# A change to a kernel

A Trainium2 kernel in Tile for eight cores. Each change is traced through the code before it is run; then its result is given, and at the end why.

## The inputs

From the reference program:

~~~python
kernel_name = 'mk_hybrid_d1_jaxref_r8_1c411d'
~~~

The reference program's inputs, by name, type and shape, before any split over the cores:

~~~text
L0_attn_a_x: bfloat16 [16, 256, 128]
L0_attn_a_W_q: bfloat16 [128, 128]
L0_attn_a_W_k: bfloat16 [128, 128]
L0_attn_a_W_v: bfloat16 [128, 128]
L0_attn_b_qkv_w: bfloat16 [384, 128]
L0_attn_b_qkv_b: bfloat16 [384]
L0_attn_b_out_w: bfloat16 [128, 128]
L0_attn_b_out_b: bfloat16 [128]
L0_ffn_gate_w: bfloat16 [128, 8]
L0_ffn_gate_b: bfloat16 [8]
L0_ffn_sh_w1: bfloat16 [128, 512]
L0_ffn_sh_b1: bfloat16 [512]
L0_ffn_sh_w2: bfloat16 [512, 128]
L0_ffn_sh_b2: bfloat16 [128]
L0_ffn_ew1: bfloat16 [8, 128, 512]
L0_ffn_eb1: bfloat16 [8, 512]
L0_ffn_ew2: bfloat16 [8, 512, 128]
L0_ffn_eb2: bfloat16 [8, 128]
~~~

## The kernel

This version passes the check below. Parts that the changes do not touch are left out, as marked.

~~~python
from concourse import mybir
F32 = mybir.dt.float32
BF16 = mybir.dt.bfloat16
ALU = mybir.AluOpType
ACT = mybir.ActivationFunctionType
AX = mybir.AxisListType
EngineType = mybir.EngineType
def input_shard_spec():
    return {"L0_attn_a_x": (("core_a", "core_b", "hbm"), None, None)}
class Root:
    def __init__(self, make, slot=None, cap=0, psum=False):
        self.make, self.slot, self.cap, self.psum = make, slot, cap, psum
        self.tile = None
        self.writers, self.readers, self.users = [], [], 0
        self.avail = 0.0
        self.taken = False
        self.left = 0
        self.last = {}
    def get(self):
        if self.tile is None:
            self.tile = self.make()
        return self.tile
class View:
    def __init__(self, root, path=()):
        self.root, self.path = root, path
    def __getitem__(self, idx):
        return View(self.root, self.path + (("__getitem__", (idx,), {}),))
    def __getattr__(self, name):
        if name.startswith("_"):
            raise AttributeError(name)
        return lambda *a, **k: View(self.root, self.path + ((name, a, k),))
    def ap(self):
        v = self.root.get()
        for name, a, k in self.path:
            v = getattr(v, name)(*a, **k)
        return v
def ap_of(x):
    return x.ap() if isinstance(x, View) else x
class Op:
    def __init__(self, eng, cost, emit, reads, writes, cols=0.0, mode=None):
        self.mode = mode
        self.alt = None
        self.eng, self.cost, self.emit, self.cols = eng, cost, emit, cols
        self.roots = []
        for r in reads + writes:
            if r not in self.roots:
                self.roots.append(r)
        self.deps, self.succ, self.raw = {}, [], {}
        self.ndep = 0
        self.fin = 0.0
        self.ready = 0.0
LAT = {("PE", "PE"): 0, ("PE", "DVE"): 200, ("PE", "ACT"): 225, ("DVE", "PE"): 150, ("ACT", "PE"): 165,
       ("DVE", "ACT"): 135, ("ACT", "DVE"): 140, ("DVE", "DVE"): 125, ("ACT", "ACT"): 125,
       ("DVE", "POOL"): 140, ("POOL", "DVE"): 120, ("POOL", "POOL"): 125}
SAME = {"PE": 0, "DVE": 0, "ACT": 0, "POOL": 0, "COL": 0}
class Recorder:
    TICK = 3413.3
    BIAS = {"": -26625.0, "aa0": 61125.0, "aa1": -53125.0, "e0": 118875.0, "e1": -33500.0, "f00": 16125.0, "f01": 6125.0,
            "f10": 51625.0, "f11": 50750.0, "flags": 5375.0, "g00": 27125.0, "g01": -11000.0, "g10": 16875.0, "g11":
            47250.0, "p0": 175000.0, "p1": 76375.0, "prep": -39625.0, "prepb": 875.0, "q0": -6125.0, "q1": 13250.0, "r00":
            -43625.0, "r01": 72000.0, "r10": 78875.0, "r11": 81750.0, "t00": 8000.0, "t01": 4500.0, "t10": 78250.0, "t11":
            28125.0, "v0": 14625.0, "v1": -86625.0, "warm": -266250.0}
    ON = {"aT1": "A", "acc01": "D", "fill": 3, "gf0": "D", "gf1": "D", "kT0": "A", "nw01": "D", "pw10": "D", "pw11":
          "D", "py10": "m", "py11": "m", "qT0": "A", "qm10": "G", "qm31": "G", "qm40": "G", "qm41": "G", "qm51": "G",
          "qs11": "A", "v0": "A", "v1": "A", "w10": "A", "w11": "D", "w13": "A", "woT": "A", "wqkvT": "A", "xTa0": "D",
          "xTb10": "D", "xTb11": "D", "xTf00": "A", "xTf01": "A", "xTf11": "A", "xg000": "A", "xg001": "A", "xg011":
          "A", "xg110": "D"}
    def __init__(self):
        self.ops = []
        self.direct = False
        self.stage = ""
    def op(self, eng, cost, fn, reads, writes, cols=0.0, after=(), also=(), mode=None):
        reads = [v.root for v in reads if isinstance(v, View)]
        writes = [v.root for v in writes if isinstance(v, View)]
        if self.direct:
            fn()
            return None
        o = Op(eng, cost, fn, reads, writes, cols, mode)
        o.stage = self.stage
        def dep(p, raw):
            if p is o or p is None:
                return
            lat = LAT.get((p.eng, eng), 150) if (raw or p.eng != eng) else 0
            o.deps[p] = max(o.deps.get(p, 0), lat)
            o.raw[p] = o.raw.get(p, False) or raw
        for r in reads:
            for p in r.writers:
                dep(p, True)
        for r in writes:
            for p in r.writers + r.readers:
                dep(p, False)
        for p in after:
            dep(p, False)
        o.roots += [v.root for v in also]
        for r in reads:
            r.readers.append(o)
        for r in writes:
            r.writers.append(o)
        for r in o.roots:
            r.users += 1
        self.ops.append(o)
        return o
    def plan(self, start, phase, delta):
        ops = self.ops
        for o in ops:
# ... lines 106 to 121 left out
        mode = None
        cand = [o for o in ops if o.ndep == 0]
        order = []
# ... lines 125 to 178 left out
def kernel(tc, ins, outs):
    nc = tc.nc
    P = 128
    NB = 2
    NE = 9
    C = 64
    FORCE = 0
# ... lines 186 to 189 left out
    with st:
# ... lines 191 to 196 left out
        R = Recorder()
        serial = [0]
        def T(shape, dt, name):
            return cst.tile(shape, dt, name=name, tag=name)
        def CT(shape, dt, name, avail=0.0):
            t = T(shape, dt, name)
            r = Root(lambda: t)
            r.tile = t
            r.avail = avail
            return t, View(r)
        def S(shape, dt, name):
            if R.direct:
                return View(Root(lambda: fbk.tile(shape, dt, name="fb_" + name, tag="fb_" + name)))
            serial[0] += 1
            n = f"{name}_{serial[0]}"
            return View(Root(lambda: cst.tile(shape, dt, name=n, tag=n)))
        def RT(shape, dt, name):
            return View(Root(lambda: rot.tile(shape, dt, name=name, tag=name), slot="rot_" + name, cap=6))
        def PS(pool, shape, dt, name):
            p = {"h": ps_h, "o": ps_o, "m": ps_m}[pool]
            return View(Root(lambda: p.tile(shape, dt, name=name, tag=pool), slot=pool, cap=2, psum=True))
        def run(engine, meth, kw):
            return lambda: getattr(engine, meth)(**{k: ap_of(v) for k, v in kw.items()})
        def split(kw):
            w = [kw[k] for k in ("out", "accum_out") if k in kw]
            r = [v for k, v in kw.items() if k not in ("out", "accum_out")]
            return r, w
        def D(meth, cost, after=(), **kw):
            r, w = split(kw)
            return R.op("DVE", cost, run(nc.vector, meth, kw), r, w, after=after)
        def A(meth, cost, after=(), **kw):
            r, w = split(kw)
            return R.op("ACT", cost, run(nc.scalar, meth, kw), r, w, after=after)
        def G(meth, cost, after=(), **kw):
            r, w = split(kw)
            return R.op("POOL", cost, run(nc.gpsimd, meth, kw), r, w, after=after)
        def DG(key, first, cd, cg, meth, **kw):
            o = G(meth, cg, **kw) if R.ON.get(key, first) == "G" else D(meth, cd, **kw)
            if o:
                o.alt = (key, first, {"D": ("DVE", cd), "G": ("POOL", cg)})
            return o
        def CP(key, first, n, out, in_, bf=False):
            ca, cd = 51 + 0.833 * n, 64 + (0.525 if bf else 1.04) * n
            on = R.ON.get(key, first) == "A"
            o = A("copy", ca, out=out, in_=in_) if on else D("tensor_copy", cd, out=out, in_=in_)
            if o:
                o.alt = (key, first, {"D": ("DVE", cd), "A": ("ACT", ca)})
            return o
        def MM(dst, lhsT, rhs, n, start=True, stop=True, rows=128, cost=None, after=(), also=()):
            def fn():
                for v in also:
                    v.root.get()
                nc.tensor.matmul(ap_of(dst), lhsT=ap_of(lhsT), rhs=ap_of(rhs), start=start, stop=stop)
            return R.op("PE", max(27.0, n * 0.513) if cost is None else cost, fn, [lhsT, rhs], [dst], cols=n * rows / 128, after=after, also=also, mode=rows)
        def TR(dst, src, ident, n=128, cost=None, after=(), mode=128):
            def fn():
                nc.tensor.transpose(ap_of(dst), ap_of(src), ap_of(ident))
            return R.op("PE", n * 0.513 if cost is None else cost, fn, [src, ident], [dst], cols=n, after=after, mode=mode)
# ... lines 255 to 293 left out
        for e0 in (0, 2, 4, 6):
# ... lines 295 to 297 left out
        for e0 in (0, 4):
# ... lines 299 to 309 left out
        idbt, idb = CT([P, P], BF16, "idb", 1900)
# ... lines 311 to 314 left out
        mhalft, mhalf = CT([P, 8], F32, "mhalf")
# ... lines 316 to 328 left out
        nc.gpsimd.affine_select(out=mmatt[:], in_=idbt[:], compare_op=ALU.not_equal, fill=-1.0, base=-127,
                                pattern=[[0, P]], channel_multiplier=1)
        nc.gpsimd.memset(mmatt[:, 127:128], 0.0)
        utrit, utri = CT([P, P], BF16, "utri", 3900)
        nc.gpsimd.memset(utrit[:], 1.0)
        nc.gpsimd.affine_select(out=utrit[:], in_=utrit[:], compare_op=ALU.is_gt, fill=0.0, base=0,
                                pattern=[[1, P]], channel_multiplier=-1)
        iott, iot = CT([P, C, 8], BF16, "iot", 3900)
        nc.gpsimd.iota(iott[:], pattern=[[1, C], [0, 8]], base=1, channel_multiplier=0, allow_small_or_imprecise_dtypes=True)
        hmaskt, hmask = CT([P, 16], F32, "hmask", 4500)
        nc.gpsimd.memset(hmaskt[:], 1.0)
        nc.gpsimd.affine_select(out=hmaskt[:], in_=hmaskt[:], compare_op=ALU.is_ge, fill=0.0, base=0,
                                pattern=[[-8, 16]], channel_multiplier=1)
        nc.gpsimd.affine_select(out=hmaskt[:], in_=hmaskt[:], compare_op=ALU.is_ge, fill=0.0, base=7,
                                pattern=[[8, 16]], channel_multiplier=-1)
        hm8t, hm8 = CT([P, 8], F32, "hm8")
        D("tensor_tensor", 70, out=hm8[:], in0=hmask[:, 0:8], in1=hmask[:, 8:16], op=ALU.add)
        hm4t, hm4 = CT([P, 4], F32, "hm4")
        D("tensor_tensor", 70, out=hm4[:], in0=hm8[:, 0:4], in1=hm8[:, 4:8], op=ALU.add)
        e127t, e127 = CT([1, P], BF16, "e127")
        nc.vector.memset(e127t[:], 0.0)
        nc.vector.memset(e127t[:, 127:128], 1.0)
        xn_all, xq_all, va_all = {}, {}, {}
        for l in range(2):
            for b in range(NB):
                t, xn_all[l, b] = CT([P, 2, P], BF16, f"xnf{l}{b}")
                nc.vector.memset(t[:, :, 127:128], 1.0)
        for b in range(NB):
            t, xq_all[b] = CT([P, 2, P], BF16, f"xnq{b}")
            nc.vector.memset(t[:, :, 127:128], 1.0)
            t, va_all[b] = CT([P, 2, 16, 9], BF16, f"vaug{b}")
            nc.vector.memset(t[:, :, :, 8:9], 1.0)
        cntst, cnts = CT([1, 4, 16], F32, "cnts")
        denst, dens = CT([P, NB, 32], F32, "dens")
        FX = (272, 256)
        send, sendv = [], []
        for b in range(NB):
            t, v = CT([P, FX[b]], BF16, f"send{b}")
            send.append(t)
            sendv.append(v)
        every = [T([P, 8, FX[b]], BF16, f"every{b}") for b in range(NB)]
        resb = [sendv[b][:, 0:256].rearrange("p (t d) -> p t d", t=2) for b in range(NB)]
        nc.gpsimd.memset(send[0][:, 256:272], 0.0)
        _, waT = CT([P, 3, P], BF16, "waT")
        _, gwp = CT([P, 8], F32, "gwp")
        _, wqkvT = CT([P, 3, P], BF16, "wqkvT")
        _, woT = CT([P, P], BF16, "woT")
        cmatt, cmat = CT([P, P], BF16, "cmat")
        nidbt, nidb = CT([P, P], BF16, "nidb")
        def prep_attna():
            pw = PS("m", [P, 3, P], BF16, "pw")
            for i in (1, 0, 2):
                TR(pw[:, i, :], wa[i][:], idb[:])
            CP("waT", "D", 384, waT[:], pw[:], True)
        def prep_gate():
            D("tensor_scalar", 102, out=cmat[:], in0=idb[:], scalar1=-1.0 / P, scalar2=None, op0=ALU.add)
            ps = PS("m", [P, 8], F32, "pg")
            MM(ps[:], cmat[:], gw[:], 8)
            D("tensor_copy", 73, out=gwp[:], in_=ps[:])
        def prep_w1(e, eng):
            pw = PS("o", [P, 512], F32, "pw1")
            MM(pw[:], mmat[:], w1w[e][:, :], 512)
            CP(f"w1{e}", eng, 512, w1p[e][0:127, :], pw[0:127])
        def prep_attnb():
            D("tensor_scalar", 102, out=nidb[:], in0=idb[:], scalar1=-1.0, scalar2=None, op0=ALU.mult)
            w127 = S([P, 3, P], BF16, "w127")
            G("tensor_copy", 500, out=w127[:], in_=wqkv[:, :, 127:128].to_broadcast([P, 3, P]))
            ps = PS("m", [P, 3, P], F32, "pwb")
            for i in range(3):
                MM(ps[:, i, :], wqkv[:, i, :], idb[:], 128, True, False)
                MM(ps[:, i, :], w127[:, i, :], nidb[:], 128, False, False)
                MM(ps[:, i, :], e127[:], bqkv[:, i * P:(i + 1) * P], 128, False, True, rows=1)
            CP("wqkvT", "D", 384, wqkvT[:], ps[:])
            po = PS("m", [P, P], BF16, "pwo")
            TR(po[:], wo[:], idb[:])
            CP("woT", "D", 128, woT[:], po[:], True)
        def ln_stats(src, tag):
            stt = S([P, 2, 6], F32, tag + "st")
            mv = S([P, 2, 2], F32, tag + "mv")
            for t in range(2):
                D("bn_stats", 202, out=stt[:, t, :], in_=src[:, t, :])
            for t in range(2):
                D("bn_aggr", 75, out=mv[:, t, :], in_=stt[:, t, :])
            ve = S([P, 2], F32, tag + "ve")
            D("tensor_scalar", 70, out=ve[:], in0=mv[:, :, 1], scalar1=1e-5, scalar2=None, op0=ALU.add)
            rstd = S([P, 2], F32, tag + "rs")
            G("tensor_tensor", 664, out=rstd[:], in0=ve[:], in1=mhalf[:, 0:2], op=ALU.pow)
            return mv, rstd
        def normalize(dst, src, mv, rstd, n=P):
            for t in range(2):
                D("tensor_scalar", 257, out=dst[:, t, 0:n], in0=src[:, t, 0:n], scalar1=mv[:, t, 0:1],
                  scalar2=rstd[:, t:t + 1], op0=ALU.subtract, op1=ALU.mult)
        gelus, exps, hfirst, sfirst = [], [], [], []
        dumr, dumv = CT([1, 8], F32, "dumv")
        table = []
        def load_table(func, after):
            return A("activation", 1350, out=dumv[:], in_=mhalf[0:1, :], func=func, after=after)
        def gelu(out_, in_):
            gelus.append(A("activation", 904, out=out_, in_=in_, func=ACT.Gelu_apprx_tanh, after=table[-1:]))
        def attn_a(b):
            stt = S([P, 2, 6], F32, "ast")
            mv = S([P, 2, 2], F32, "amv")
            xc = S([P, 2, P], BF16, "xca")
            for t in range(2):
                D("bn_stats", 202, out=stt[:, t, :], in_=xb[b][:, t, :])
            for t in range(2):
                D("bn_aggr", 75, out=mv[:, t, :], in_=stt[:, t, :])
            for t in range(2):
                D("tensor_scalar", 163, out=xc[:, t, :], in0=xb[b][:, t, :], scalar1=mv[:, t, 0:1], scalar2=None, op0=ALU.subtract)
            pt = PS("m", [P, 2, P], BF16, "pt")
            for t in range(2):
                TR(pt[:, t, :], xc[:, t, :], idb[:])
            xT = S([P, 2, P], BF16, "xTa")
            CP(f"xTa{b}", "A", 256, xT[:], pt[:], True)
            ve = S([P, 2], F32, "ave")
            D("tensor_scalar", 70, out=ve[:], in0=mv[:, :, 1], scalar1=1e-5, scalar2=None, op0=ALU.add)
            pqkv = PS("h", [P, 2, 512], F32, "pqkv")
            for t in range(2):
# ... lines 447 to 471 left out
            gf = S([P, P], F32, "gf")
            CP(f"gf{b}", "A", 128, gf[:], pg[:])
            x1 = S([P, 2, P], F32, "x1")
            for t in range(2):
                D("scalar_tensor_tensor", 263, out=x1[:, t, :], in0=pqkv[:, t, 0:128], scalar=rr[:, t:t + 1],
                  in1=gf[:], op0=ALU.mult, op1=ALU.mult)
            D("tensor_tensor", 335, out=x1[:], in0=x1[:], in1=xb[b][:], op=ALU.add)
            return x1
        def ffn_head(b, x1, layer):
            pt = PS("m", [P, 2, P], F32, "ptf")
            for t in range(2):
                TR(pt[:, t, :], x1[:, t, :], idf[:], cost=131)
            xTf = S([P, 2, P], F32, "xTf")
            CP(f"xTf{layer}{b}", "D", 256, xTf[:], pt[:])
            mv, rstd = ln_stats(x1, "f")
            pl = PS("m", [P, 2, 8], F32, "pl")
            for t in range(2):
                MM(pl[:, t, :], xTf[:, t, :], gwp[:], 8, cost=250)
            lg = S([P, 2, 8], F32, "lg")
            for t in range(2):
                D("scalar_tensor_tensor", 130, out=lg[:, t, :], in0=pl[:, t, :], scalar=rstd[:, t:t + 1], in1=gb[:], op0=ALU.mult, op1=ALU.add)
            xn = xn_all[layer, b]
            normalize(xn, x1, mv, rstd, 127)
            ptb = PS("m", [P, 2, P], BF16, "ptfb")
            for t in range(2):
                TR(ptb[:, t, :], xn[:, t, :], idb[:])
            xTb = S([P, 2, P], BF16, "xTb")
            CP(f"xTb{layer}{b}", "A", 256, xTb[:], ptb[:], True)
            r1 = S([P, 2], F32, "r1")
            mr = S([P, 2], F32, "mr")
            G("tensor_scalar", 177, out=r1[:], in0=rstd[:], scalar1=1.0, scalar2=None, op0=ALU.add)
            D("scalar_tensor_tensor", 70, out=mr[:], in0=mv[:, :, 0], scalar=-1.0, in1=rstd[:], op0=ALU.mult, op1=ALU.mult)
            acc = S([P, 2, P], F32, "acc")
            for t in range(2):
                DG(f"acc{layer}{b}", "G", 257, 421, "tensor_scalar", out=acc[:, t, :], in0=x1[:, t, :], scalar1=r1[:, t:t + 1],
                  scalar2=mr[:, t:t + 1], op0=ALU.mult, op1=ALU.add)
            G("tensor_tensor", 623, out=acc[:], in0=acc[:], in1=b2r[:].unsqueeze(1).to_broadcast([P, 2, P]), op=ALU.add)
            return xn, xTb, lg, acc
        def norm_weights(lg, mask, mx, dt, key):
            dd = S([P, 2, 8], F32, "dd")
            DG("nw" + key, "G", 85, 170, "tensor_tensor", out=dd[:], in0=lg, in1=mx.to_broadcast([P, 2, 8]), op=ALU.subtract)
            th = S([P, 2, 8], F32, "th")
            A("activation", 107, out=th[:], in_=dd[:], func=ACT.Tanh, scale=0.5)
            e2 = S([P, 2, 8], F32, "e2")
            e1 = S([P, 2, 8], F32, "e1")
            DG("nw" + key, "G", 85, 210, "tensor_scalar", out=e2[:], in0=th[:], scalar1=-1.0, scalar2=1.0, op0=ALU.mult, op1=ALU.add)
            DG("nw" + key, "G", 85, 210, "tensor_scalar", out=e1[:], in0=th[:], scalar1=1.0, scalar2=None, op0=ALU.add)
            D("reciprocal", 169, out=e2[:], in_=e2[:])
            DG("nw" + key, "G", 85, 170, "tensor_tensor", out=e1[:], in0=e1[:], in1=e2[:], op=ALU.mult)
            me = S([P, 2, 2, 8], F32, "me")
            DG("nw" + key, "G", 85, 170, "tensor_tensor", out=me[:, 0], in0=e1[:], in1=mask, op=ALU.mult)
            DG("nw" + key, "G", 85, 210, "tensor_scalar", out=me[:, 1], in0=e1[:], scalar1=1e-9, scalar2=None, op0=ALU.mult)
            zz = S([P, 2, 2], F32, "zz")
            D("tensor_reduce", 95, out=zz[:], in_=me[:], op=ALU.add, axis=AX.X)
            zm = S([P, 2], F32, "zm")
            DG("nw" + key, "G", 85, 170, "tensor_tensor", out=zm[:], in0=zz[:, 0], in1=zz[:, 1], op=ALU.add)
            we = S([P, 2, 8], dt, "we")
            D("reciprocal", 81, out=zm[:], in_=zm[:])
            DG("nw" + key, "G", 85, 170, "tensor_tensor", out=we[:], in0=me[:, 0], in1=zm[:].unsqueeze(2).to_broadcast([P, 2, 8]), op=ALU.mult)
            return we
        def shared_mlp(xTb, acc):
            ph = PS("h", [P, 4, 256], F32, "ph")
            for c in range(4):
                MM(ph[:, c, :], w1p[0][:, c::4], xTb[:].rearrange("p t n -> p (t n)"), 256, after=sfirst[-1:])
            h = RT([P, 4, 256], BF16, "h")
            gelu(h[:], ph[:])
            po = PS("o", [P, 2, P], F32, "po")
            for t in range(2):
                for c in range(4):
                    MM(po[:, t, :], h[:, c, t * P:(t + 1) * P], w2[0][:, c, :], 128, c == 0, c == 3)
            D("tensor_tensor", 335, out=acc[:], in0=po[:], in1=acc[:], op=ALU.add)
        def ffn_route(b, x1, layer):
            xnb, xTb, lg, acc = ffn_head(b, x1, layer)
            top = S([P, 2, 8], F32, "top")
            for t in range(2):
                D("max", 73, out=top[:, t, :], in_=lg[:, t, :])
            mask = S([P, 2, 8], BF16, "mask")
            D("tensor_tensor", 85, out=mask[:], in0=lg[:], in1=top[:, :, 1:2].to_broadcast([P, 2, 8]), op=ALU.is_ge)
            pp = PS("m", [P, 2, 16], F32, "ppos")
            mflat = mask[:].rearrange("p t e -> p (t e)")
            MM(pp[:, 0, :], utri[:], mflat, 16)
            MM(pp[0:1, 1, :], ones_c[:], mflat, 16, cost=70)
            posm = S([P, 2, 8], BF16, "posm")
            D("scalar_tensor_tensor", 85, out=posm[:].rearrange("p t e -> p (t e)"), in0=pp[:, 0, :], scalar=1.0, in1=mflat, op0=ALU.add, op1=ALU.mult)
            D("tensor_copy", 81, out=cnts[:, layer * 2 + b, :], in_=pp[0:1, 1, :])
            pm = S([P, 2, C, 8], BF16, "pm")
            D("tensor_tensor", 602, out=pm[:], in0=iot[:].unsqueeze(1).to_broadcast([P, 2, C, 8]),
              in1=posm[:].unsqueeze(2).to_broadcast([P, 2, C, 8]), op=ALU.is_equal)
            xg = S([P, 8, 2, C], BF16, "xg")
            for t in range(2):
                px = PS("m", [P, C, 8], F32, "px")
                MM(px[:].rearrange("p c e -> p (c e)"), xnb[:, t, :], pm[:, t].rearrange("p c e -> p (c e)"), 512)
                CP(f"xg{t}{layer}{b}", "A" if t else "D", 512, xg[:, :, t, :], px[:].rearrange("p c e -> p e c"))
            we = norm_weights(lg[:], mask[:], top[:, :, 0:1], BF16, f"{layer}{b}")
            pwm = S([P, 2, C, 8], BF16, "pwm")
            for t in range(2):
                DG(f"pw{layer}{b}", "G", 335, 1105, "tensor_tensor", out=pwm[:, t], in0=pm[:, t], in1=we[:, t].unsqueeze(1).to_broadcast([P, C, 8]), op=ALU.mult)
            return b, layer, xTb, acc, xg, pwm
        def ffn_body(state):
            b, layer, xTb, acc, xg, pwm = state
            fst, gst = f"f{layer}{b}", f"g{layer}{b}"
            R.stage = fst
            shared_mlp(xTb, acc)
            R.stage = f"t{layer}{b}"
            pT = PS("m", [P, 8, P], BF16, "pT")
            for e in range(8):
                for t in range(2):
                    TR(pT[t * C:(t + 1) * C, e, :], pwm[:, t, :, e], idb[:], cost=58, mode="pT")
            qs = S([P, 8, P], BF16, "qs")
            CP(f"qs{layer}{b}", "D", 1024, qs[:], pT[:], True)
            ys = []
            for ep in range(4):
                R.stage = fst
                ph = PS("h", [P, 2, 4, P], F32, "phe")
                for i in range(2):
                    e = ep * 2 + i
                    for c in range(4):
                        m = MM(ph[:, i, c, :], w1p[e + 1][:, c::4], xg[:, e].rearrange("p t c -> p (t c)"), 128, after=sfirst[-1:])
                h = RT([P, 2, 4, P], BF16, "h")
                gelu(h[:], ph[:])
                R.stage = gst
                po = PS("o", [P, 2, P], F32, "pys")
                for i in range(2):
                    for c in range(4):
                        MM(po[:, i, :], h[:, i, c, :], w2[ep * 2 + i + 1][:, c, :], 128, c == 0, c == 3)
                y = S([P, 2, P], BF16, "ys")
                D("tensor_tensor", 335, out=y[:], in0=po[:], in1=b2[:, ep * 2:ep * 2 + 2, :], op=ALU.add)
                ys.append(y)
            hfirst.append(m)
            py = [PS(R.ON.get(f"py{layer}{b}", "o"), [P, P], F32, "py") for _ in range(2)]
            for e in range(8):
                for t in range(2):
                    MM(py[t][:], qs[t * C:(t + 1) * C, e, :], ys[e // 2][t * C:(t + 1) * C, e % 2, :], 128, e == 0, e == 7, rows=64, cost=36,
                       also=py[1:] if e == t == 0 else ())
            if layer == 0:
                res = S([P, 2, P], F32, "x2")
            else:
                res = resb[b]
            for t in range(2):
                D("tensor_tensor", 202, out=res[:, t, :], in0=py[t][:], in1=acc[:, t, :], op=ALU.add)
            return res
        def ffn_dense(b, x1, layer):
            xn, xTb, lg, acc = ffn_head(b, x1, layer)
            mx = S([P, 2, 1], F32, "mx")
            D("tensor_reduce", 85, out=mx[:, :, 0], in_=lg[:], op=ALU.max, axis=AX.X)
            cg = S([P, 2, 8, 8], F32, "cg")
            ce = S([P, 2, 8, 8], F32, "ce")
            ltm = S([P, 8, 8], F32, "ltm")
            nc.gpsimd.memset(ap_of(ltm[:]), 1.0)
            nc.gpsimd.affine_select(out=ap_of(ltm[:]), in_=ap_of(ltm[:]), compare_op=ALU.is_gt, fill=0.0, base=0,
                                    pattern=[[1, 8], [-1, 8]], channel_multiplier=0)
            for t in range(2):
                li = lg[:, t, :].unsqueeze(2).to_broadcast([P, 8, 8])
                lj = lg[:, t, :].unsqueeze(1).to_broadcast([P, 8, 8])
                D("tensor_tensor", 85, out=cg[:, t], in0=lj, in1=li, op=ALU.is_gt)
                D("tensor_tensor", 85, out=ce[:, t], in0=lj, in1=li, op=ALU.is_equal)
            D("tensor_tensor", 85, out=ce[:], in0=ce[:], in1=ltm[:].unsqueeze(1).to_broadcast([P, 2, 8, 8]), op=ALU.mult)
            D("tensor_tensor", 85, out=cg[:], in0=cg[:], in1=ce[:], op=ALU.add)
            rk = S([P, 2, 8], F32, "rk")
            D("tensor_reduce", 85, out=rk[:], in_=cg[:], op=ALU.add, axis=AX.X)
            D("tensor_scalar", 85, out=rk[:], in0=rk[:], scalar1=1.5, scalar2=None, op0=ALU.is_lt)
            shared_mlp(xTb, acc)
            we = norm_weights(lg[:], rk[:], mx[:], F32, "")
            res = acc if layer == 0 else resb[b]
            for e in range(8):
                ph = PS("h", [P, 4, 256], F32, "phd")
                for c in range(4):
                    MM(ph[:, c, :], w1p[e + 1][:, c::4], xTb[:].rearrange("p t n -> p (t n)"), 256)
                h = RT([P, 4, 256], BF16, "h")
                gelu(h[:], ph[:])
                po = PS("o", [P, 2, P], F32, "pod")
                for t in range(2):
                    for c in range(4):
                        MM(po[:, t, :], h[:, c, t * P:(t + 1) * P], w2[e + 1][:, c, :], 128, c == 0, c == 3)
                yd = S([P, 2, P], F32, "yd")
                D("tensor_tensor", 335, out=yd[:], in0=po[:], in1=b2[:, e:e + 1, :].to_broadcast([P, 2, P]), op=ALU.add)
                dst = res if e == 7 else acc
                for t in range(2):
                    D("scalar_tensor_tensor", 263, out=dst[:, t, :], in0=yd[:, t, :], scalar=we[:, t, e:e + 1],
                      in1=acc[:, t, :], op0=ALU.mult, op1=ALU.add)
            return res
        def attn_pre(b, x2, safe=False):
            mv, rstd = ln_stats(x2, "b")
            xn = xq_all[b]
            normalize(xn, x2, mv, rstd, 127)
            pt = PS("m", [P, 2, P], BF16, "ptb")
            for t in range(2):
                TR(pt[:, t, :], xn[:, t, :], idb[:])
            xT = S([P, 2, P], BF16, "xTq")
            CP(f"xTq{b}", "D", 256, xT[:], pt[:], True)
            xTv = xT[:].rearrange("p t n -> p (t n)")
            kT = S([P, 256], BF16, "kT")
            qT = S([P, 256], BF16, "qT")
            pq = PS("m", [P, 2, 256], F32, "pq")
            for i in range(2):
                MM(pq[:, i, :], wqkvT[:, i, :], xTv, 256)
            CP(f"qT{b}", "D", 256, qT[:], pq[:, 0, :])
            CP(f"kT{b}", "D", 256, kT[:], pq[:, 1, :])
            W = 16 if safe else int(R.ON.get(f"st{b}", "16"))
            hm = {16: hmask, 8: hm8, 4: hm4}[W]
            qm = []
            for j in range(W):
                q2 = S([P, 256], BF16, f"qm{j}")
                DG(f"qm{j // 2}{b}", "D", 196, 894, "tensor_scalar", out=q2[:], in0=qT[:], scalar1=hm[:, j:j + 1], scalar2=None, op0=ALU.mult)
                qm.append(q2)
            pv = PS("m", [P, 2, P], F32, "pv")
            for t in range(2):
                MM(pv[:, t, :], xT[:, t, :], wqkvT[:, 2, :], 128)
            v = va_all[b]
            for t in range(2):
                CP(f"v{b}", "D", 128, v[:, t, :, 0:8], pv[:, t, :].rearrange("p (h r) -> p h r", r=8))
            return W, qm, kT, v
        def attn_exp(b, qkv, safe=False):
            W, qm, kT, v = qkv
            po = PS("o", [P, 2, 16, 9], F32, "poa")
            if safe:
                for h in range(16):
                    pr = S([P, 2, 2, P], BF16, "prs")
                    for qb in range(2):
# ... lines 691 to 693 left out
                        D("tensor_reduce", 300, out=nm[:], in_=ph[:], op=ALU.max, axis=AX.X)
                        D("tensor_scalar", 70, out=nm[:], in0=nm[:], scalar1=-(8 ** -0.5), scalar2=None, op0=ALU.mult)
                        pe = S([P, 2, P], BF16, "pe")
                        A("activation", 264, out=pe[:].rearrange("p k n -> p (k n)"), in_=ph[:], func=ACT.Exp, scale=8 ** -0.5, bias=nm[:])
                        pt2 = PS("m", [P, 2, P], BF16, "pt2")
                        for kb in range(2):
                            TR(pt2[:, kb, :], pe[:, kb, :], idb[:])
                        D("tensor_copy", 198, out=pr[:, :, qb, :], in_=pt2[:])
                    for qb in range(2):
                        for kb in range(2):
                            MM(po[:, qb, h, :], pr[:, kb, qb, :], v[:, kb, h, :], 9, kb == 0, kb == 1)
                return po
            base = R.stage
            rows = 8 * W
            for hp in range(8):
                if W == 16:
# ... lines 710 to 753 left out
        def share(b):
            with tc.collective(replica_groups=[list(range(8))], shared_outs=[every[b][:]], sems=1) as cc:
                (recv,) = cc.sems
                cc.remote_dma_broadcast_einops(every[b][:], send[b][:], remote_sem=recv, repeat="R p f -> S p R f")
                cc.wait_inc(recv, 16, acquire=[every[b][:]])
        def store(b):
            nc.sync.dma_start(out=out.rearrange("(r b) (p t) d -> b p r (t d)", b=2, t=2)[b], in_=every[b][:, :, 0:256])
        def flags():
            bad = S([P, 2], F32, "bad")
            dm = S([P, 2], F32, "dm")
# ... lines 764 to 774 left out
        R.stage = "aa0"
# ... lines 776 to 780 left out
        R.stage = "prep"
# ... lines 782 to 784 left out
        R.stage = "warm"
# ... lines 786 to 789 left out
        R.stage = "prepb"
        prep_attnb()
        for b in range(NB):
            R.stage = f"r0{b}"
            r0.append(ffn_route(b, x1[b], 0))
        for b in range(NB):
            R.stage = f"f0{b}"
            y.append(ffn_body(r0[b]))
        for b in range(NB):
            R.stage = f"q{b}"
            q.append(attn_pre(b, y[b]))
        R.stage = "e0"
        table.append(load_table(ACT.Exp, gelus[:]))
        for b in range(NB):
            R.stage = f"e{b}"
            po.append(attn_exp(b, q[b]))
        for b in range(NB):
            R.stage = f"p{b}"
            x3 = attn_post(b, y[b], po[b])
            R.stage = f"r1{b}"
            s.append(ffn_route(b, x3, 1))
        R.stage = "flags"
        flags()
        R.stage = "f10"
        table.append(load_table(ACT.Gelu_apprx_tanh, exps[:]))
        ffn_body(s[0])
        def early():
            share(0)
            store(0)
        R.op("COL", 0.0, early, [sendv[0]], [], after=[o for o in R.ops if o.eng == "POOL"])
        R.stage = "f11"
        ffn_body(s[1])
        order = R.plan({"PE": 0.0, "DVE": 1100.0, "ACT": 2500.0, "POOL": 4300.0, "COL": 0.0}, 8600.0, 60.0)
        tc_engines = {EngineType.PE, EngineType.Activation, EngineType.DVE, EngineType.Pool}
        with tc.manual_schedule(engines=tc_engines):
            for o in order:
                o.emit()
        share(1)
        store(1)
        R.direct = True
        fm = T([P, 1], F32, "fm")
        nc.vector.tensor_reduce(out=fm[:], in_=every[0][:, :, 256:258], op=ALU.max, axis=AX.XY)
        pf = ps_m.tile([1, 1], F32, name="pf", tag="m")
        nc.tensor.matmul(pf[:], lhsT=ones_cf[:], rhs=fm[:], start=True, stop=True)
        fi = T([1, 1], mybir.dt.int32, "fi")
        nc.vector.tensor_scalar(out=fi[:], in0=pf[:], scalar1=0.5, scalar2=None, op0=ALU.is_gt)
        rv = nc.values_load(fi[:], min_val=0, max_val=1, skip_runtime_bounds_check_because="a comparison writes 0 or 1")
        with tc.If(rv > FORCE):
            for b in range(NB):
                xa = ffn_dense(b, attn_a(b), 0)
                xa = attn_post(b, xa, attn_exp(b, attn_pre(b, xa, True), True), True)
                ffn_dense(b, xa, 1)
            for b in range(NB):
                share(b)
                store(b)
~~~

## The check

Each version is built for the chip and then run in the instruction-level simulator with its race detector on. The run must end, and the outputs must be finite and agree with the reference within bounds. A version can fail by a data race, a semaphore race, a deadlock, NaN or inf, wrong values, a read of memory that it has not written, or a refusal by the build. The simulator fills memory that was never written with NaN and refuses most reads of bytes that still belong to an earlier tile. Tile gives a tile its slot at its first write; tiles of one tag take their slots in the order in which the code first writes them, while other ready work may be reordered; a deadlock over slots is found when the kernel is built.

## Change 1, to the kernel above

~~~diff
--- before.py
+++ after.py
@@ -49,22 +49,23 @@
         self.ndep = 0
         self.fin = 0.0
         self.ready = 0.0
-LAT = {("PE", "PE"): 0, ("PE", "DVE"): 200, ("PE", "ACT"): 225, ("DVE", "PE"): 150, ("ACT", "PE"): 165,
+LAT = {("SP", "DVE"): 0, ("PE", "PE"): 0, ("PE", "DVE"): 200, ("PE", "ACT"): 225, ("DVE", "PE"): 150, ("ACT", "PE"): 165,
        ("DVE", "ACT"): 135, ("ACT", "DVE"): 140, ("DVE", "DVE"): 125, ("ACT", "ACT"): 125,
        ("DVE", "POOL"): 140, ("POOL", "DVE"): 120, ("POOL", "POOL"): 125}
 SAME = {"PE": 0, "DVE": 0, "ACT": 0, "POOL": 0, "COL": 0}
 class Recorder:
     TICK = 3413.3
-    BIAS = {"": -26625.0, "aa0": 61125.0, "aa1": -53125.0, "e0": 118875.0, "e1": -33500.0, "f00": 16125.0, "f01": 6125.0,
-            "f10": 51625.0, "f11": 50750.0, "flags": 5375.0, "g00": 27125.0, "g01": -11000.0, "g10": 16875.0, "g11":
-            47250.0, "p0": 175000.0, "p1": 76375.0, "prep": -39625.0, "prepb": 875.0, "q0": -6125.0, "q1": 13250.0, "r00":
-            -43625.0, "r01": 72000.0, "r10": 78875.0, "r11": 81750.0, "t00": 8000.0, "t01": 4500.0, "t10": 78250.0, "t11":
-            28125.0, "v0": 14625.0, "v1": -86625.0, "warm": -266250.0}
-    ON = {"aT1": "A", "acc01": "D", "fill": 3, "gf0": "D", "gf1": "D", "kT0": "A", "nw01": "D", "pw10": "D", "pw11":
-          "D", "py10": "m", "py11": "m", "qT0": "A", "qm10": "G", "qm31": "G", "qm40": "G", "qm41": "G", "qm51": "G",
-          "qs11": "A", "v0": "A", "v1": "A", "w10": "A", "w11": "D", "w13": "A", "woT": "A", "wqkvT": "A", "xTa0": "D",
-          "xTb10": "D", "xTb11": "D", "xTf00": "A", "xTf01": "A", "xTf11": "A", "xg000": "A", "xg001": "A", "xg011":
-          "A", "xg110": "D"}
+    BIAS = {"": -27000.0, "aa0": 9250.0, "aa1": -91750.0, "e0": 44000.0, "e1": -49375.0, "f00": 55750.0, "f01": 14000.0,
+            "f10": 61500.0, "f11": 2375.0, "flags": -51000.0, "g00": 78125.0, "g01": 15875.0, "g10": -11750.0, "g11":
+            -5875.0, "m0": -93875.0, "m1": -57625.0, "n00": -75125.0, "n01": 64125.0, "n10": 76375.0, "n11": 129250.0,
+            "p0": 82125.0, "p1": 90000.0, "prep": -74750.0, "prepb": 34250.0, "q0": 57000.0, "q1": 36125.0, "r00":
+            23750.0, "r01": 135875.0, "r10": 59125.0, "r11": 50500.0, "t00": 23375.0, "t01": 9375.0, "t10": 78250.0,
+            "t11": 13125.0, "v0": 12375.0, "v1": -101750.0, "warm": -292625.0}
+    ON = {"fill": 2, "gf0": "D", "gf1": "D", "pw10": "D", "pw11": "D", "py01": "m", "py10": "m", "py11": "m", "qT0":
+          "A", "qm31": "G", "qm41": "G", "qm50": "G", "qm61": "G", "qm70": "G", "qs11": "A", "rows01": "A", "rows10":
+          "A", "sp10": "D", "v0": "A", "v1": "A", "va0": "D", "w10": "A", "w11": "D", "w13": "A", "w16": "A", "w17":
+          "D", "wqkvT": "A", "xTa0": "D", "xTb01": "D", "xTb10": "D", "xTf00": "A", "xTf01": "A", "xg000": "A", "xg001":
+          "A", "xg011": "A", "xg100": "D", "xg110": "D"}
     def __init__(self):
         self.ops = []
         self.direct = False
@@ -358,6 +359,15 @@
             nc.vector.memset(t[:, :, 127:128], 1.0)
             t, va_all[b] = CT([P, 2, 16, 9], BF16, f"vaug{b}")
             nc.vector.memset(t[:, :, :, 8:9], 1.0)
+        cidxt, cidx = CT([P, 1], F32, "cidx", 5000)
+        nc.gpsimd.iota(cidxt[0:C], pattern=[[0, 1]], base=1, channel_multiplier=1, allow_small_or_imprecise_dtypes=True)
+        nc.gpsimd.iota(cidxt[C:P], pattern=[[0, 1]], base=1, channel_multiplier=1, allow_small_or_imprecise_dtypes=True)
+        pw_all = {}
+        for l in range(2):
+            for b in range(NB):
+                t, pw_all[l, b] = CT([P, P], BF16, f"posw{l}{b}")
+                nc.gpsimd.memset(t[:], 0.0)
+        scr = [nc.dram_tensor(f"scr{i}", [2, 2048], BF16) for i in range(4)]
         cntst, cnts = CT([1, 4, 16], F32, "cnts")
         denst, dens = CT([P, NB, 32], F32, "dens")
         FX = (272, 256)
@@ -409,10 +419,8 @@
                 D("bn_stats", 202, out=stt[:, t, :], in_=src[:, t, :])
             for t in range(2):
                 D("bn_aggr", 75, out=mv[:, t, :], in_=stt[:, t, :])
-            ve = S([P, 2], F32, tag + "ve")
-            D("tensor_scalar", 70, out=ve[:], in0=mv[:, :, 1], scalar1=1e-5, scalar2=None, op0=ALU.add)
             rstd = S([P, 2], F32, tag + "rs")
-            G("tensor_tensor", 664, out=rstd[:], in0=ve[:], in1=mhalf[:, 0:2], op=ALU.pow)
+            G("scalar_tensor_tensor", 664, out=rstd[:], in0=mv[:, :, 1], scalar=1e-5, in1=mhalf[:, 0:2], op0=ALU.add, op1=ALU.pow)
             return mv, rstd
         def normalize(dst, src, mv, rstd, n=P):
             for t in range(2):
@@ -497,6 +505,8 @@
                 TR(ptb[:, t, :], xn[:, t, :], idb[:])
             xTb = S([P, 2, P], BF16, "xTb")
             CP(f"xTb{layer}{b}", "A", 256, xTb[:], ptb[:], True)
+            hst = R.stage
+            R.stage = "n" + hst[1:]
             r1 = S([P, 2], F32, "r1")
             mr = S([P, 2], F32, "mr")
             G("tensor_scalar", 177, out=r1[:], in0=rstd[:], scalar1=1.0, scalar2=None, op0=ALU.add)
@@ -506,8 +516,9 @@
                 DG(f"acc{layer}{b}", "G", 257, 421, "tensor_scalar", out=acc[:, t, :], in0=x1[:, t, :], scalar1=r1[:, t:t + 1],
                   scalar2=mr[:, t:t + 1], op0=ALU.mult, op1=ALU.add)
             G("tensor_tensor", 623, out=acc[:], in0=acc[:], in1=b2r[:].unsqueeze(1).to_broadcast([P, 2, P]), op=ALU.add)
+            R.stage = hst
             return xn, xTb, lg, acc
-        def norm_weights(lg, mask, mx, dt, key):
+        def norm_weights(lg, mask, mx, we, key):
             dd = S([P, 2, 8], F32, "dd")
             DG("nw" + key, "G", 85, 170, "tensor_tensor", out=dd[:], in0=lg, in1=mx.to_broadcast([P, 2, 8]), op=ALU.subtract)
             th = S([P, 2, 8], F32, "th")
@@ -525,10 +536,8 @@
             D("tensor_reduce", 95, out=zz[:], in_=me[:], op=ALU.add, axis=AX.X)
             zm = S([P, 2], F32, "zm")
             DG("nw" + key, "G", 85, 170, "tensor_tensor", out=zm[:], in0=zz[:, 0], in1=zz[:, 1], op=ALU.add)
-            we = S([P, 2, 8], dt, "we")
             D("reciprocal", 81, out=zm[:], in_=zm[:])
-            DG("nw" + key, "G", 85, 170, "tensor_tensor", out=we[:], in0=me[:, 0], in1=zm[:].unsqueeze(2).to_broadcast([P, 2, 8]), op=ALU.mult)
-            return we
+            DG("nw" + key, "G", 85, 170, "tensor_tensor", out=we, in0=me[:, 0], in1=zm[:].unsqueeze(2).to_broadcast([P, 2, 8]), op=ALU.mult)
         def shared_mlp(xTb, acc):
             ph = PS("h", [P, 4, 256], F32, "ph")
             for c in range(4):
@@ -551,34 +560,54 @@
             mflat = mask[:].rearrange("p t e -> p (t e)")
             MM(pp[:, 0, :], utri[:], mflat, 16)
             MM(pp[0:1, 1, :], ones_c[:], mflat, 16, cost=70)
-            posm = S([P, 2, 8], BF16, "posm")
-            D("scalar_tensor_tensor", 85, out=posm[:].rearrange("p t e -> p (t e)"), in0=pp[:, 0, :], scalar=1.0, in1=mflat, op0=ALU.add, op1=ALU.mult)
+            posw = pw_all[layer, b]
+            pwv = posw[:, 0:32].rearrange("p (t v e) -> p t v e", t=2, v=2)
+            posm = pwv[:, :, 0, :]
+            D("scalar_tensor_tensor", 85, out=posm, in0=pp[:, 0, :].rearrange("p (t e) -> p t e", t=2), scalar=1.0, in1=mask[:], op0=ALU.add, op1=ALU.mult)
             D("tensor_copy", 81, out=cnts[:, layer * 2 + b, :], in_=pp[0:1, 1, :])
             pm = S([P, 2, C, 8], BF16, "pm")
             D("tensor_tensor", 602, out=pm[:], in0=iot[:].unsqueeze(1).to_broadcast([P, 2, C, 8]),
-              in1=posm[:].unsqueeze(2).to_broadcast([P, 2, C, 8]), op=ALU.is_equal)
+              in1=posm.unsqueeze(2).to_broadcast([P, 2, C, 8]), op=ALU.is_equal)
             xg = S([P, 8, 2, C], BF16, "xg")
             for t in range(2):
                 px = PS("m", [P, C, 8], F32, "px")
                 MM(px[:].rearrange("p c e -> p (c e)"), xnb[:, t, :], pm[:, t].rearrange("p c e -> p (c e)"), 512)
                 CP(f"xg{t}{layer}{b}", "A" if t else "D", 512, xg[:, :, t, :], px[:].rearrange("p c e -> p e c"))
-            we = norm_weights(lg[:], mask[:], top[:, :, 0:1], BF16, f"{layer}{b}")
-            pwm = S([P, 2, C, 8], BF16, "pwm")
-            for t in range(2):
-                DG(f"pw{layer}{b}", "G", 335, 1105, "tensor_tensor", out=pwm[:, t], in0=pm[:, t], in1=we[:, t].unsqueeze(1).to_broadcast([P, C, 8]), op=ALU.mult)
-            return b, layer, xTb, acc, xg, pwm
+            R.stage = f"n{layer}{b}"
+            norm_weights(lg[:], mask[:], top[:, :, 0:1], pwv[:, :, 1, :], f"{layer}{b}")
+            qs = S([P, 8, P], BF16, "qs")
+            pwm = None
+            if R.ON.get(f"sp{layer}{b}", "T") == "D":
+                pT = PS("m", [P, P], BF16, "pT")
+                TR(pT[:], posw[:], idb[:])
+                rows = S([32, P], BF16, "rows")
+                CP(f"rows{layer}{b}", "D", 128, rows[:], pT[0:32, :], True)
+                k = layer * 2 + b
+                pb = S([P, 2, 8, P], BF16, "pb")
+                def spread():
+                    nc.sync.dma_start(out=scr[k].rearrange("t (r n) -> (t r) n", n=P), in_=ap_of(rows[:]))
+                    for t in range(2):
+                        nc.sync.dma_start(out=ap_of(pb[t * C:(t + 1) * C].rearrange("p v e n -> p (v e n)")),
+                                          in_=scr[k][t:t + 1, :].to_broadcast([C, 2048]))
+                R.op("SP", 6200.0, spread, [rows], [pb])
+                D("scalar_tensor_tensor", 1196, out=qs[:], in0=pb[:, 0], scalar=cidx[:, 0:1], in1=pb[:, 1], op0=ALU.is_equal, op1=ALU.mult)
+            else:
+                pwm = S([P, 2, C, 8], BF16, "pwm")
+                for t in range(2):
+                    DG(f"pw{layer}{b}", "G", 335, 1105, "tensor_tensor", out=pwm[:, t], in0=pm[:, t], in1=pwv[:, t, 1, :].unsqueeze(1).to_broadcast([P, C, 8]), op=ALU.mult)
+            return b, layer, xTb, acc, xg, qs, pwm
         def ffn_body(state):
-            b, layer, xTb, acc, xg, pwm = state
+            b, layer, xTb, acc, xg, qs, pwm = state
             fst, gst = f"f{layer}{b}", f"g{layer}{b}"
             R.stage = fst
             shared_mlp(xTb, acc)
             R.stage = f"t{layer}{b}"
-            pT = PS("m", [P, 8, P], BF16, "pT")
-            for e in range(8):
-                for t in range(2):
-                    TR(pT[t * C:(t + 1) * C, e, :], pwm[:, t, :, e], idb[:], cost=58, mode="pT")
-            qs = S([P, 8, P], BF16, "qs")
-            CP(f"qs{layer}{b}", "D", 1024, qs[:], pT[:], True)
+            if pwm is not None:
+                pT = PS("m", [P, 8, P], BF16, "pT")
+                for e in range(8):
+                    for t in range(2):
+                        TR(pT[t * C:(t + 1) * C, e, :], pwm[:, t, :, e], idb[:], cost=58, mode="pT")
+                CP(f"qs{layer}{b}", "D", 1024, qs[:], pT[:], True)
             ys = []
             for ep in range(4):
                 R.stage = fst
@@ -631,7 +660,8 @@
             D("tensor_reduce", 85, out=rk[:], in_=cg[:], op=ALU.add, axis=AX.X)
             D("tensor_scalar", 85, out=rk[:], in0=rk[:], scalar1=1.5, scalar2=None, op0=ALU.is_lt)
             shared_mlp(xTb, acc)
-            we = norm_weights(lg[:], rk[:], mx[:], F32, "")
+            we = S([P, 2, 8], F32, "we")
+            norm_weights(lg[:], rk[:], mx[:], we[:], "")
             res = acc if layer == 0 else resb[b]
             for e in range(8):
                 ph = PS("h", [P, 4, 256], F32, "phd")
@@ -670,10 +700,12 @@
             W = 16 if safe else int(R.ON.get(f"st{b}", "16"))
             hm = {16: hmask, 8: hm8, 4: hm4}[W]
             qm = []
+            R.stage = f"m{b}"
             for j in range(W):
                 q2 = S([P, 256], BF16, f"qm{j}")
                 DG(f"qm{j // 2}{b}", "D", 196, 894, "tensor_scalar", out=q2[:], in0=qT[:], scalar1=hm[:, j:j + 1], scalar2=None, op0=ALU.mult)
                 qm.append(q2)
+            R.stage = f"q{b}"
             pv = PS("m", [P, 2, P], F32, "pv")
             for t in range(2):
                 MM(pv[:, t, :], xT[:, t, :], wqkvT[:, 2, :], 128)
@@ -819,7 +851,7 @@
         R.op("COL", 0.0, early, [sendv[0]], [], after=[o for o in R.ops if o.eng == "POOL"])
         R.stage = "f11"
         ffn_body(s[1])
-        order = R.plan({"PE": 0.0, "DVE": 1100.0, "ACT": 2500.0, "POOL": 4300.0, "COL": 0.0}, 8600.0, 60.0)
+        order = R.plan({"PE": 0.0, "DVE": 1100.0, "ACT": 2500.0, "POOL": 5300.0, "COL": 0.0, "SP": 0.0}, 8600.0, 60.0)
         tc_engines = {EngineType.PE, EngineType.Activation, EngineType.DVE, EngineType.Pool}
         with tc.manual_schedule(engines=tc_engines):
             for o in order:
~~~

### Trace

1. The diff, hunk by hunk.
 - `LAT` gains `("SP", "DVE"): 0`; `BIAS` and `ON` get new values.
 - New constants are `cidx` [128,1] F32, four `posw{l}{b}` [128,128] BF16 set to zero, and four DRAM tensors `scr{i}` [2,2048] BF16.
 - `ln_stats` drops `ve` and folds the add into one Pool `scalar_tensor_tensor`.
 - `ffn_head`, `ffn_route` and `attn_pre` change stage names (`n..`, `m..`).
 - `norm_weights` writes into a view passed by the caller.
 - `ffn_route` keeps positions and weights in `posw`. Under `sp{layer}{b}` it builds `qs` through tag `m`, `rows`, `scr[k]` and `pb`; otherwise it builds `pwm`.
 - `ffn_body` makes `pT` only if `pwm` exists.
 - `ffn_dense` allocates `we`. `plan` gets an "SP" start time and a later POOL start.

2. Tables. New stages are `n00`..`n11`, `m0` and `m1`, and all six are keys of the new `BIAS`. `hst[1:]` of "r10" is "10", so the stage becomes "n10" and is restored before `return xn, xTb, lg, acc`. `attn_pre` ends in `R.stage = f"q{b}"`, the stage that its caller set. Does the "SP" engine reach a table without it? `SAME` has "COL" but no "SP". The body of `plan` is partly left out, so how `SAME` is used there cannot be read. The printed call does give "SP" a start time, and `LAT.get(..., 150)` has a default.

3. `ON` picks engines only between legal pairs. `"py01": "m"` moves two `py` tiles of f01 to tag `m`, cap 2. Can the pair hold both slots while something that it needs also wants `m`? The first matmul takes both through `also=py[1:]`. It reads `qs`, whose `pT` has already been evacuated, and `ys[0]`. Later trips read `ys[1]`..`ys[3]`, which need `h` and `o` slots and no `m`. The two `py` are then drained by the DVE adds into `res`. None of these reads wants `m` while the pair holds its slots, so a cycle over `m` is unlikely.

4. `ln_stats`: `in0=mv[:, :, 1], scalar=1e-5, in1=mhalf[:, 0:2], op0=ALU.add, op1=ALU.pow`. The result is (var + 1e-5) to the power held in `mhalf`, as the two old instructions gave. All operands are in SBUF, so the Pool's lack of PSUM access is not touched. The read of `mv` is now DVE to POOL and is recorded through `reads`. `ve` has no remaining reader in `ln_stats`; `attn_a` makes its own. Whether Pool takes this opcode the Trainium skill does not say. The pow on Pool is unchanged, and the form has one immediate and two tensors of shape [128,2].

5. `cidx`: two iotas with base 1 and multiplier 1, on partitions 0..63 and 64..127, output [64,1]. Counting from each operand's own first partition, partition 0 gets 1, 63 gets 64, 64 gets 1 and 127 gets 64. That matches `iot`, whose base is 1 over c = 0..63.

6. `posw` columns. `posw[:, 0:32]` as (t v e) with t=2, v=2, e=8 places position (t,e) at 16t+e and weight at 16t+8+e. `posm` is [128,2,8]; its inputs `pp[:, 0, :]` split by t=2, and `mask[:]`, have the same shape. `posm.unsqueeze(2)` gives [128,2,1,8], broadcast to [128,2,64,8] as before. Values are at most 128 per t block and therefore exact in BF16.

7. Who writes `posw` before the transpose? The Pool memset covers all 128 columns. The DVE writes v=0, and the last instruction of `norm_weights` writes v=1 as `out=we`. Both views share the root of `posw`, so the weight write depends on the position write and on the `pm` reader, and the transpose depends on both. Columns 32..127 stay zero, so neither NaN nor unwritten bytes enter the transpose. The memsets precede the recorded operations in the traced program, and the tile's history orders the later DVE write behind them.

8. The new path. Only `"sp10": "D"` is set, so it runs for layer 1, batch 0, with k = 2. The transpose writes BF16 `pT` [128,128], even runs in one bank. The copy takes `pT[0:32]` to `rows` [32,128]. Row r is column r of `posw`: rows 0..7 positions t=0, 8..15 weights t=0, 16..23 positions t=1, 24..31 weights t=1. `"t (r n) -> (t r) n"` gives 32 rows of 128, so scr[2][0] holds rows 0..15 and scr[2][1] rows 16..31.

9. The read back: t=0 fills `pb[0:64]`, t=1 fills `pb[64:128]`, each partition with 2048 elements as (v e n). 2·8·128 = 2048, so the sizes agree. The repeated element is on the source side, which the DMA rules permit. Both DMAs are HWDGE with no cast (BF16 throughout). At 64 rows over 16 engines the descriptor count is tiny.

10. Does anything order the read of `scr[2]` behind its write? The Trainium skill's DMA page says that two DMAs on one queue are not ordered and that the second must wait for the first's completion semaphore. The code writes no wait of its own. It relies on Tile, which makes all semaphores from the tensors that instructions access. `scr[k]` is a named tensor of `nc`, not a pool tile, and the three `dma_start` calls are traced in order through access patterns on the same tensor. SP is outside `tc_engines`, so Tile also schedules them. Per-tensor tracking covers the pair if it includes DRAM tensors; no printed line takes them out of it. This stays the riskiest access, but nothing shows it unordered.

11. `qs[t*64+c, e, n] = (pb[:,0] == cidx) * pb[:,1]`. For partition 70 (t=1, c=6) it compares the position of token n with 7 and multiplies by that token's weight. The old `pT` put `pwm[n, t, c, e]` at row t·64+c, the same number with the same BF16 weight. Unmasked tokens have position 0 and never match 1..64. The DVE instruction has two SBUF inputs that both start at partition 0, so the quadrant hazard does not arise. `cidx` is F32 [128,1], one pointer scalar.

12. Recorder ordering of the path: `R.op("SP", 6200.0, spread, [rows], [pb])` follows the copy, and the DVE instruction reads root `pb`. Both DMA halves are emitted within one operation ahead of that reader, and Tile makes it wait for both. Could SP be blocked by `store(0)` ahead of it? `early` needs `sendv[0]`, whose writer `res` needs `qs`, which needs `spread`; so `spread` is emitted first and no cycle forms.

13. The else path for 00, 01 and 11: `pwv[:, t, 1, :]` is [128,8], broadcast to [128,64,8], and `qs` is then filled from `pT` in `ffn_body`. With `pwm` None the `qs` of 10 is already complete. The returned tuple has seven fields and is unpacked into seven.

14. `ffn_dense`: `we` is F32 [128,2,8], written through `we[:]` and read as `we[:, t, e:e + 1]`. In direct mode `S` makes a fallback tile, and the view is resolved once per root.

15. Space: `pb` 4096 + `rows` 256 + four `posw` 1024 bytes per partition, less `pwm` of 10 (2048) and small tiles. Net growth is near 2.8 KiB; the total cannot be formed from the printed lines.

16. Weighing: indices, values and writers agree everywhere. The open points are tracking of `scr` in DRAM, the missing "SP" in `SAME`, and the Pool opcode, none shown to fail. The riskiest access is the broadcast read of `scr[k]`; the traced order on one named tensor, with Tile placing the wait, is what closes it. The forecast is that the version passes, with a DRAM race the likeliest alternative.

Verdict before the run: it passes the check (chance of passing: 66 in 100).

### Result

The version was refused by the build.

~~~text
ValueError: I-354: Engine Pool is invalid for TensorScalarPtr instruction. Must be DVE. A scalar_tensor_tensor runs only on the Vector engine (DVE), and the compiler refuses the program. Use nc.vector.scalar_tensor_tensor
~~~

## Trying a fix

The message says that a scalar_tensor_tensor runs only on DVE and that the build found one on Pool. Step 4 of the trace named this opcode as an open point and did not settle it. In `ln_stats` the change replaced the DVE `tensor_scalar` add and the Pool `tensor_tensor` pow by one `G("scalar_tensor_tensor", ...)`, and `G` sends the method to `nc.gpsimd`. That line set the refusal off. Every other printed `scalar_tensor_tensor` goes through `D`, and no `DG` call names it, so no second place needs mending. The repair has to supply var + 1e-5 and then the power, each in a form that its engine takes. The two instructions that passed before do so. Moving the fused form to DVE would put `ALU.pow` on an engine where no printed line uses it.

~~~diff
--- before.py
+++ after.py
@@ -421,5 +421,7 @@
                 D("bn_aggr", 75, out=mv[:, t, :], in_=stt[:, t, :])
             rstd = S([P, 2], F32, tag + "rs")
-            G("scalar_tensor_tensor", 664, out=rstd[:], in0=mv[:, :, 1], scalar=1e-5, in1=mhalf[:, 0:2], op0=ALU.add, op1=ALU.pow)
+            ve = S([P, 2], F32, tag + "ve")
+            D("tensor_scalar", 70, out=ve[:], in0=mv[:, :, 1], scalar1=1e-5, scalar2=None, op0=ALU.add)
+            G("tensor_tensor", 664, out=rstd[:], in0=ve[:], in1=mhalf[:, 0:2], op=ALU.pow)
             return mv, rstd
         def normalize(dst, src, mv, rstd, n=P):
~~~

Both restored instructions were accepted in the version that passed, so this refusal should not return. Each call of `ln_stats` gains a [128,2] F32 tile, 8 bytes per partition before padding, which is small beside `pb`. The first fault may have hidden another one: the missing "SP" in `SAME`, the ordering of `scr[2]` through DRAM, the total space, or a deadlock over slots under the new order. These hold the chance down. Chance of passing: 77 in 100.

The patched version passed the check.

The run confirms that the two-instruction form of `ln_stats` cures the fault for the check, and the version was not run on a chip. None of the faults that the forecast feared showed: the race detector raised nothing over `scr[2]`, and neither the space nor the slots stopped the build. Given up is only the fusion in `ln_stats`: a small `ve` tile and one DVE instruction return. The `posw` and `spread` path stays.

## Why change 1 failed

The deciding rule comes from the build's message: the build accepts a `scalar_tensor_tensor` on the Vector engine alone, whatever its ALU operations and wherever its operands lie. Before the change these lines were protected by the split in `ln_stats`: the add ran through `D` as a `tensor_scalar`, and only the power went through `G`, as a `tensor_tensor`.

On a chip. The build refuses this version, so no program exists and nothing reaches a chip.

The trace in hindsight. Step 4 is the one that went wrong. It left "Whether Pool takes this opcode" open, then argued that "The pow on Pool is unchanged" and that the form has one immediate and two tensors. That carried legality from `tensor_tensor` over to a different instruction. Step 16 then listed "the Pool opcode" among points "none shown to fail" and ranked a DRAM race as the likeliest alternative.

The printed kernel offered a hint: `G` is used with `tensor_tensor`, `tensor_scalar` and `tensor_copy`, while each printed `scalar_tensor_tensor` before the change goes through `D`. A first use on an engine deserved the highest rank.

The refusal said nothing about `scr`. The patched version keeps that path as the change wrote it and passed with the race detector on, so the check bears out the conclusion of step 10. It also passed with no "SP" in `SAME`, the point that step 2 left open.

To carry over. When a change moves an operation to a different builder method on Pool, check that exact method and engine pair, not just the ALU operation or the operands' memory: `scalar_tensor_tensor` is accepted only on the Vector engine.
